# A change to a kernel

A Trainium2 kernel in raw Bass. Each change is traced through the code before it is run; then its result is given, and at the end why.

## The inputs

The reference program's inputs, by name, type and shape:

~~~text
L0_attn_x: float32 [4, 1024, 128]
L0_attn_ln_gamma: float32 [128]
L0_attn_ln_beta: float32 [128]
L0_attn_w_qkv: float32 [128, 384]
L0_attn_b_qkv: float32 [384]
L0_attn_w_out: float32 [128, 128]
L0_attn_b_out: float32 [128]
L0_ffn_Wg_s: float32 [256, 128]
L0_ffn_Wu_s: float32 [256, 128]
L0_ffn_Wd_s: float32 [128, 256]
L0_ffn_Wg: float32 [8, 256, 128]
L0_ffn_Wu: float32 [8, 256, 128]
L0_ffn_Wd: float32 [8, 128, 256]
L0_ffn_Wr: float32 [8, 128]
L0_ffn_rb: float32 [8]
L1_attn_Wq: float32 [2048, 128]
L1_attn_Wk: float32 [2048, 128]
L1_attn_Wv: float32 [2048, 128]
L1_attn_Wo: float32 [128, 2048]
L1_attn_lambda_q1: float32 [8, 128]
L1_attn_lambda_k1: float32 [8, 128]
L1_attn_lambda_q2: float32 [8, 128]
L1_attn_lambda_k2: float32 [8, 128]
L1_attn_rms_scale: float32 [256]
L1_ffn_w_gate: float32 [352, 128]
L1_ffn_w_up: float32 [352, 128]
L1_ffn_w_down: float32 [128, 352]
~~~

## The kernel

This version passes the check below. Parts that the changes do not touch are left out, as marked.

~~~python
import math
from contextlib import ExitStack
import concourse.bass as bass
from concourse import mybir
ALU = mybir.AluOpType
ACT = mybir.ActivationFunctionType
AX = mybir.AxisListType.X
F32 = mybir.dt.float32
F32R = mybir.dt.float32r
I32 = mybir.dt.int32
B, T, C = 4, 1024, 128
NT = T // 128
# ... lines 13 to 17 left out
    def now(self):
        return (self, self.n)
def flat(waits):
    if isinstance(waits, list):
        return [t for w in waits for t in flat(w)]
    return [] if waits is None else [waits]
class Lane:
    def __init__(self):
        self.items, self.seen = [], {}
    def put(self, fn, waits=None, inc=None, by=1):
        for sem, value in flat(waits):
            if self.seen.get(sem, 0) < value:
                self.seen[sem] = value
                self.items.append((None, sem, value))
        self.items.append((fn, inc, by))
        if inc is not None:
            inc.n += by
            return inc.now()
        return None
    def play(self, eng):
        for fn, sem, value in self.items:
# ... lines 39 to 44 left out
class Ring:
    def __init__(self, slots):
        self.slots, self.free, self.i = slots, [None] * len(slots), 0
    def take(self):
        k = self.i % len(self.slots)
        self.i += 1
        return k, self.slots[k], self.free[k]
# ... lines 52 to 54 left out
        self.pe, self.act, self.dve, self.pool, self.sp = (Lane() for _ in range(5))
        self.count = 0
    def sem(self, name):
        return Sem(self.ctx.enter_context(self.nc.semaphore(name)))
    def at(self, name, shape, dt, offset):
        return self.nc.alloc_sbuf_tensor_at(name, shape, dt, offset=offset)
def layer0_attention(pg, io, g, following=()):
    nc, pe, act, dve, pool, sp = pg.nc, pg.pe, pg.act, pg.dve, pg.pool, pg.sp
    P, xres, ident, xn = g.P, g.xres, g.ident, g.xn
    SCALE = float(8.0 ** -0.5)
    NU = 4 * B
    top = g.free_from
    def sb(name, shape, dt=F32):
        nonlocal top
        n = 4
        for d in shape[1:]:
            n *= d
        t = pg.at(name, shape, dt, top)
        top += (n + 31) // 32 * 32
        g.high = max(g.high, top)
        return t
    Kp, Qs = [None] * 3, [None] * 3
    for i in (1, 2):
        Kp[i] = sb(f"a_Kp{i}", [128, 4, T], F32R)
        Qs[i] = sb(f"a_Qs{i}", [128, T], F32R)
# ... lines 80 to 83 left out
    hn = sb("a_hn", [128, NT, 128])
# ... lines 85 to 89 left out
    Kp[0] = sb("a_Kp0", [128, 4, T], F32R)
    Qs[0] = sb("a_Qs0", [128, T], F32R)
    PT = [[sb(f"a_PT{j}_{i}", [128, T]) for i in range(2)] for j in range(4)]
    Vp = [sb(f"a_Vp{i}", [128, NT * 144 + 32]) for i in range(2)]
# ... lines 94 to 96 left out
    Oa = sb("a_Oa", [128, NT, 128])
    Oc = sb("a_Oc", [128, T])
    wo = sb("a_wo", [128, 128])
    bqk = sb("a_bqk", [128, 2, 4])
    msk = sb("a_msk", [128, 2])
    gb = sb("a_gb", [128, 2])
# ... lines 103 to 113 stand in the diff
    s_z = pg.sem("a_z")
    s_hT = pg.sem("a_hT_pe")
    s_hTa = pg.sem("a_hT_act")
    s_hh = pg.sem("a_hh")
# ... lines 118 to 122 left out
    s_qs = pg.sem("a_qs")
    s_kd = [pg.sem(f"a_kdma{i}") for i in range(3)]
    s_mm = pg.sem("a_max_pe")
    s_mx = pg.sem("a_max_dve")
# ... lines 127 to 132 stand in the diff
    s_pv = pg.sem("a_pv")
    s_oe = pg.sem("a_oe")
    s_ot = pg.sem("a_ot_pe")
    s_rc = pg.sem("a_rc")
# ... lines 137 to 141 left out
    s_xn = pg.sem("a_xn")
    for dst, src in ((wqk[:, :, :, :], io["wqk"]), (wv[:, :], io["wv"]), (wo[:, :], io["wo0"]),
                     (bqk[:, :, :], io["bqk"]), (msk[:, :], io["msk"]), (gb[:, :], io["gb"]),
                     (bvo[:, :, :], io["bvo"].broadcast_to([128, 2, 128]))):
        t_w = sp.put(lambda e, dst=dst, src=src: e.dma_start(dst, src), inc=s_w, by=16)
    for i in range(3):
        t_kz = pool.put(lambda e, i=i: e.memset(Kp[i][:, :, :].bitcast(F32), 0.0), inc=s_z)
    for i in range(2):
        t_vz = pool.put(lambda e, i=i: e.memset(Vp[i][:, :], 1.0), inc=s_z)
    t = dve.put(lambda e: e.tensor_copy(wqkh[:, :, :, :], wqk[:, :, :, :]), [t_w], inc=s_ws)
    t_ws = dve.put(lambda e: e.tensor_tensor(wqkl[:, :, :, :], wqk[:, :, :, :],
# ... lines 153 to 173 stand in the diff
            tt = pe.put(lambda e, i=i: e.transpose(ps[:, 128 * i:128 * i + 128], hn[:, 4 * c + i, :], ident),
                        [fr, t_hn[b]], inc=s_hT if i == 3 else None)
        t_tr[b] = tt
        cs = slice(512 * c, 512 * c + 512)
        ta = act.put(lambda e: e.activation(hT[:, cs], ps, ACT.Identity, bias=gb[:, 1:2], scale=gb[:, 0:1]),
                     [tt, t_w, t_V.get(b - 1), t_hh.get((b - 1, c))], inc=s_hTa)
        ring.free[k] = ta
        t1 = dve.put(lambda e: e.tensor_copy(hTh[b % 2][:, cs], hT[:, cs]), [ta, hfree.get(b - 2)], inc=s_hh)
        t_hh[b, c] = dve.put(lambda e: e.tensor_tensor(hTl[b % 2][:, cs], hT[:, cs],
                                                       hTh[b % 2][:, cs].bitcast(F32), ALU.subtract),
                             [t1], inc=s_hh)
        t_hT[b] = ta
    def values(b, r):
        k, ps, fr = ring.take()
        for i in range(4):
            tt = pe.put(lambda e, i=i: e.matmul(ps[:, 128 * i:128 * i + 128],
                                                hT[:, (4 * r + i) * 128:(4 * r + i + 1) * 128], wv[:, :],
                                                start=True, stop=True),
                        [fr, t_hT[b], t_w], inc=s_v if i == 3 else None)
        dst = Vp[b % 2][:, 0:NT * 144].rearrange("p (t h d) -> p t h d", t=NT, d=9)[:, 4 * r:4 * r + 4, :, 0:8]
        src = ps.rearrange("p (t h d) -> p t h d", t=4, d=8)
        bv = bvo[:, 0, :].rearrange("p (h d) -> p h d", d=8)
        for i in range(4):
            td = dve.put(lambda e, i=i: e.tensor_tensor(dst[:, i], src[:, i], bv, ALU.add),
                         [tt, t_vz, t_pv.get((4 * b - 5, 7))], inc=s_vd)
        ring.free[k] = td
        t_V[b] = td
    t_Q, t_K = {}, {}
    t_pv, t_st, t_m = {}, {}, {}
    tqr = Ring([0, 1])
    def project(u, w, c):
        b, gr = divmod(u, 4)
        k, ps, fr = ring.take()
# ... lines 207 to 213 left out
        q, _, _ = tqr.take()
        ta = act.put(lambda e: e.activation(tq[q][:, :], ps, ACT.Identity, bias=bqk[:, w, gr:gr + 1]),
                     [tt, tqr.free[q]], inc=s_tq)
        ring.free[k] = ta
        tp = pool.put(lambda e: e.tensor_scalar(th[q][:, :].bitcast(F32R), tq[q][:, :], 1.0, 0.0,
                                                ALU.mult, ALU.add), [ta], inc=s_th)
        dst = Qs[u % 3] if w == 0 else Kc[u % 2]
        before = [t_st.get(u - 3)] if w == 0 else [s_kd[(u - 2) % 3].now() if u >= 2 else None]
        td = dve.put(lambda e: e.scalar_tensor_tensor(out=dst[:, cs], in0=th[q][:, :], scalar=msk[:, w:w + 1],
                                                      in1=tq[q][:, :], op0=ALU.mult, op1=ALU.add),
                     [tp, *before], inc=s_qs)
        tqr.free[q] = td
# ... lines 226 to 233 left out
    def maxima(u, t, j, half):
        k, ps, fr = ring.take()
        tt = pe.put(lambda e: e.matmul(ps, Qs[u % 3][:, 128 * t:128 * t + 128],
                                       Kp[u % 3][:, j, 512 * half:512 * half + 512], start=True, stop=True),
                    [fr, t_Q[u, 0], t_Q[u, 1], t_K[u]], inc=s_mm)
        ring.free[k] = dve.put(lambda e: e.tensor_reduce(mx2[u % 2][:, 8 * j + t, half:half + 1], ps, AX, ALU.max),
                               [tt, t_m.get((u - 2, "nm"))], inc=s_mx)
    def maxima_row1(u):
        t_m[u, "nm"] = dve.put(lambda e: e.tensor_reduce(nm[u % 2][:, :], mx2[u % 2][:, :, :], AX, ALU.max, negate=True),
                               [s_mx.now(), t_m.get((u - 2, "pe"))], inc=s_nm)
    def maxima_row2(u):
# ... lines 245 to 269 stand in the diff
        for j in range(4):
            at = 144 * kt + 9 * (4 * gr + j)
# ... lines 272 to 281 stand in the diff
                                 [tt, t_ot.get((u - 1, c))], inc=s_oe)
    t_ot, t_on = {}, {}
    t_oc = {}
    def divide(u, r):
        gr = u % 4
        b = u // 4
        k, ps, fr = ring.take()
# ... lines 289 to 294 left out
        t1 = dve.put(lambda e: e.reciprocal(rc[r][:, :, :], v[:, :, :, 8]), [tt], inc=s_rc)
        dst = Oa[:, 4 * r:4 * r + 4, 32 * gr:32 * gr + 32].rearrange("p t (j d) -> p t j d", j=4)
        td = dve.put(lambda e: e.tensor_tensor(dst, v[:, :, :, 0:8],
                                               rc[r][:, :, :].unsqueeze(3).to_broadcast([128, 4, 4, 8]), ALU.mult),
                     [t1, t_oc.get((b - 1, r))], inc=s_on)
        ring.free[k] = td
        t_on[u, r] = td
    t_oca, t_op = {}, {}
    def turn_o(b, r):
        k, ps, fr = ring.take()
# ... lines 305 to 310 left out
    def out_project(b, r):
        k, ps, fr = ring.take()
        for i in range(4):
            tt = pe.put(lambda e, i=i: e.matmul(ps[:, 128 * i:128 * i + 128],
                                                Oc[:, (4 * r + i) * 128:(4 * r + i + 1) * 128], wo[:, :],
                                                start=True, stop=True),
                        [fr, t_oca[b, r], t_w], inc=s_op if i == 3 else None)
        t_op[b, r] = tt
        xs = xres[:, 8 * b + 4 * r:8 * b + 4 * r + 4, :].rearrange("p t c -> p (t c)")
        g.t_x1[b, r] = ring.free[k] = dve.put(lambda e: e.tensor_tensor(xs, ps, xs, ALU.add),
# ... lines 321 to 365 stand in the diff
    for s in range(8 * NU + 8 + DELTA + 1 + 1):
# ... lines 367 to 388 stand in the diff
    LAG = 3
    def __init__(self, pg, io, g):
        self.pg, self.io, self.g = pg, io, g
        top = g.free_from
        def sb(name, shape, dt=F32):
            nonlocal top
            n = 4
            for d in shape[1:]:
                n *= d
            t = pg.at("b_" + name, shape, dt, top)
            top += (n + 31) // 32 * 32
            g.high = max(g.high, top)
            return t
# ... lines 402 to 421 left out
        self.xn = g.xn
# ... lines 423 to 429 left out
        self.cwd = pg.nc.dram_tensor("cw_scratch", [B, 2, 8, 4, 128], F32).ap()
# ... lines 431 to 436 left out
        self.t_w, self.t_xh, self.t_x, self.t_rp, self.t_xTpe, self.t_cw = {}, {}, {}, {}, {}, {}
        self.t_xuse, self.t_cwuse = {}, {}
        self.t_scr = None
    def small_weights(self):
        pg, io = self.pg, self.io
# ... lines 442 to 448 left out
        self.t_wr = pg.dve.put(lambda e: e.tensor_tensor(self.wrl[:, :], self.wr[:, :], self.wrh[:, :].bitcast(F32),
                                                         ALU.subtract), [t], inc=self.s["wsplit"])
    def load(self, n):
        self.t_w[n] = self.pg.sp.put(lambda e: e.dma_start(self.stg[n % 3][:, :], self.io["moe"][n]),
                                     [self.t_w.get((n - 3, "s")), *self.g.a_early_free()],
                                     inc=self.s["stg"][n % 3], by=16)
    def split(self, n):
        dve = self.pg.dve
        t = dve.put(lambda e: e.tensor_copy(self.wh[:, n, :], self.stg[n % 3][:, :]), [self.t_w[n]],
                    inc=self.s["wsplit"])
# ... lines 459 to 471 stand in the diff
        for i in range(4):
            tt = pe.put(lambda e, i=i: e.transpose(ps[:, 128 * i:128 * i + 128], self.xn[:, 4 * c + i, :], g.ident),
                        [fr, self.t_n], inc=self.s["xT_pe"] if i == 3 else None)
        g.t_xn.append(tt)
        cs = slice(512 * c, 512 * c + 512)
        ta = act.put(lambda e: e.activation(self.xh[b % 2][:, cs], ps, ACT.Copy),
                     [tt, self.t_xuse.get(b - 2), *(g.a_early_free() if b == 0 else ())], inc=self.s["xh"])
        g.ring.free[k] = self.t_x[b, c] = dve.put(
            lambda e: e.tensor_tensor(self.xl[b % 2][:, cs], ps, self.xh[b % 2][:, cs].bitcast(F32), ALU.subtract),
            [ta, self.t_xuse.get(b - 2)], inc=self.s["xl"])
    def route(self, b, c):
        pe, dve, g = self.pg.pe, self.pg.dve, self.g
        k, ps, fr = g.ring.take()
# ... lines 485 to 491 left out
        g.ring.free[k] = self.t_rp[b, c] = dve.put(lambda e: e.tensor_tensor(
            self.rt[0][:, 4 * c:4 * c + 4, :], ps[:, 0:32].rearrange("p (t x) -> p t x", t=4),
            self.rb[:, :].unsqueeze(1).to_broadcast([128, 4, 8]), ALU.add), [tt], inc=self.s["r"])
    def choose(self, b):
        dve, act = self.pg.dve, self.pg.act
        R, M = [r[:, :, :] for r in self.rt], [m[:, :, :] for m in self.r1]
        W8 = self.w8[:, :].unsqueeze(1).to_broadcast([128, NT, 8])
        wide = [m.to_broadcast([128, NT, 8]) for m in M]
        ta = act.put(lambda e: e.activation(R[1], R[0], ACT.Exp, scale=-1.0), [self.t_rp[b, 1]], inc=self.s["r_act"])
# ... lines 501 to 516 left out
    def spread(self, b):
        pe, act, sp, g = self.pg.pe, self.pg.act, self.pg.sp, self.g
        k, ps, fr = g.ring.take()
        self.t_cw[b] = tt = pe.put(lambda e: e.transpose(ps[0:64, 0:128], self.rt[5][:, :, :].rearrange("p t x -> p (t x)"),
                                                         g.ident), [fr, self.t_c], inc=self.s["cw_pe"])
        g.ring.free[k] = ta = act.put(lambda e: e.activation(self.cwT[:, :], ps[0:64, 0:128], ACT.Copy),
                                      [tt, self.t_scr], inc=self.s["cw_act"])
        for t in range(NT):
            self.t_scr = sp.put(lambda e, t=t: e.dma_start(self.cwd[b, t // 4, :, t % 4, :],
                                                           self.cwT[8 * t:8 * t + 8, :]),
                                [ta], inc=self.s["cwd"], by=16)
    def load_cw(self, b, c):
        self.t_cw[b, c] = self.pg.sp.put(lambda e: e.dma_start(
            self.cwB[c][:, :, :].rearrange("p x q -> p (x q)"),
            self.cwd[b, c].rearrange("x t q -> (x t q)").unsqueeze(0).to_broadcast([128, 4096])),
            [self.t_scr, self.t_cwuse.get((b - 1, c)), *(self.g.a_free() if b == 0 else ())],
            inc=self.s["cwb"][c], by=16)
    def run(self, tail=(), extra=()):
# ... lines 535 to 546 stand in the diff
        t_yT, t_tr = {}, {}
        t_dnl = {}
        def item(n):
            q, m = divmod(n, 2 * NE)
            b, c, x, i = q // 2, q % 2, m // 2, m % 2
            cs = slice(512 * c, 512 * c + 512)
            k, (pg_, pu), fr = pairs.take()
            passes = ((self.wh, self.xh), (self.wl, self.xh), (self.wh, self.xl))
            for half, ps, s in ((0, pg_, self.s["gate"]), (256, pu, self.s["up"])):
# ... lines 556 to 563 left out
            ta = act.put(lambda e: e.activation(self.sg[n % 3][:, :], pg_, ACT.Silu), [tg, t_hf.get(n - 3), *fence],
# ... lines 565 to 591 left out
        def finish(q):
# ... lines 593 to 598 left out
            t_tr[q] = tt
            xs = g.xres[:, 8 * b + 4 * c:8 * b + 4 * c + 4, :].rearrange("p t c -> p (t c)")
            g.ring.free[k] = g.t_x2[b, c] = dve.put(lambda e: e.tensor_tensor(xs, ps, xs, ALU.add), [tt],
                                                    inc=self.s["add"])
        N = 2 * B * 2 * NE
        hooks = {}
        for k, (fn, a) in enumerate(tail):
            hooks.setdefault(k + 1, []).append((fn, a))
        for q in range(2 * B):
            hooks.setdefault((q + 1) * 2 * NE + self.LAG + 1, []).append((finish, (q,)))
# ... lines 609 to 615 stand in the diff
            hooks.setdefault(n, []).append((fn, a))
        for n in range(N + self.LAG + 2):
            if n < N:
                item(n)
            if 0 <= n - self.LAG < N:
                down(n - self.LAG)
            for fn, a in hooks.get(n, ()):
                fn(*a)
        g.b_free = lambda: [t_dn[N - 1], g.t_x2[B - 1, 1], t_tr[2 * B - 1], t_hf[N - 1], t_h[N - 1], self.s["sc"].now(),
# ... lines 625 to 638 stand in the diff
        self.pg, self.io, self.g = pg, io, g
        top = at_w
        def sb(name, shape, dt=F32):
            nonlocal top
            n = 4
            for d in shape[1:]:
                n *= d
            t = pg.at("c_" + name, shape, dt, top)
            top += (n + 31) // 32 * 32
            g.high = max(g.high, top)
            return t
        self.mh = sb("mh", [128, 8, 256], F32R)
# ... lines 651 to 660 left out
        self.ld = sb("ld", [8, 1])
# ... lines 662 to 670 left out
        self.P = [[sb(f"P{s}_{i}", [128, T]) for i in range(4)] for s in range(2)]
# ... lines 672 to 674 left out
        self.t1 = [sb(f"T{i}", [128, 2, T], F32R) for i in range(2)]
# ... lines 676 to 692 left out
        self.t_ws, self.t_w, self.t_wpe = {}, {}, {}
        self.t_x, self.t_xk, self.t_T, self.t_S, self.t_xuse = {}, {}, {}, {}, {}
        self.t_xkuse = None
    def small(self):
        pg, io = self.pg, self.io
        sp, dve, act, pe = pg.sp, pg.dve, pg.act, pg.pe
# ... lines 699 to 712 left out
        pg, g = self.pg, self.g
        k, ps, fr = g.ring.take()
        t = pg.pe.put(lambda e: e.matmul(ps[:, 0:8], self.lam[:, 1, :], self.dg[:, :], start=True, stop=True),
                      [fr, self.t_dg], inc=self.s["lam_pe"])
        g.ring.free[k] = self.t_nlam = pg.act.put(
            lambda e: e.activation(self.nlam[:, :], ps[:, 0:8], ACT.Copy, scale=-1.0), [t], inc=self.s["lmn"])
    def load(self, h):
        self.t_w[h, "l"] = self.pg.sp.put(lambda e: e.dma_start(self.stg[h % 2][:, :, :], self.io["cw"][h]),
                                          [self.t_wpe.get(h - 2), self.t_w.get((h - 2, "v")), self.first()],
                                          inc=self.s["stg"][h % 2], by=16)
    def scale(self, h):
# ... lines 724 to 728 left out
    def fold(self, h):
        pe, act, dve, g = self.pg.pe, self.pg.act, self.pg.dve, self.g
        k, ps, fr = g.ring.take()
# ... lines 732 to 741 left out
        t1 = act.put(lambda e: e.activation(self.mh[:, h, :], ps[:, 0:256], ACT.Copy, scale=f), [tt, self.first()],
                     inc=self.s["wma"])
        t2 = act.put(lambda e: e.activation(self.gh[:, h, 256:384], ps[:, 256:384], ACT.Copy), [tt], inc=self.s["wma"])
        t3 = act.put(lambda e: e.activation(self.gh[:, h, 0:256], w[:, 8:10, :].rearrange("p a b -> p (a b)"),
                                            ACT.Copy), [self.t_w[h, "l"]], inc=self.s["wma"])
        dve.put(lambda e: e.scalar_tensor_tensor(out=self.ml[:, h, :], in0=ps[:, 0:256], scalar=f,
                                                 in1=self.mh[:, h, :].bitcast(F32), op0=ALU.mult, op1=ALU.subtract),
                [t2, self.first()], inc=self.s["wm"])
        g.ring.free[k] = dve.put(lambda e: e.tensor_tensor(self.gl[:, h, 256:384], ps[:, 256:384],
                                                           self.gh[:, h, 256:384].bitcast(F32), ALU.subtract),
                                 [t2], inc=self.s["wm"])
        self.t_w[h, "v"] = dve.put(lambda e: e.tensor_tensor(
# ... lines 754 to 766 stand in the diff
        xth, xtl = self.X[b % 2]
        for i in range(4):
            tt = pe.put(lambda e, i=i: e.transpose(ps[:, 128 * i:128 * i + 128], g.xn[:, 4 * c + i, :], g.ident),
                        [fr, self.t_n], inc=self.s["xT_pe"] if i == 3 else None)
        cs = slice(512 * c, 512 * c + 512)
        before = [self.t_xuse.get(b - 2), self.fence0() if b == 0 else self.fence1()]
        ta = act.put(lambda e: e.activation(xth[:, cs], ps, ACT.Copy), [tt, *before], inc=self.s["xT"])
        g.ring.free[k] = self.t_x[b, c] = dve.put(
            lambda e: e.tensor_tensor(xtl[:, cs], ps, xth[:, cs].bitcast(F32), ALU.subtract), [ta, *before],
            inc=self.s["xTl"])
        g.t_xn.append(tt)
    def keep_x(self, b):
        act, dve, g = self.pg.act, self.pg.dve, self.g
        xv = g.xn[:, :, :].rearrange("p t d -> p (t d)")
        before = [self.t_n, self.t_xkuse, self.fence0() if b == 0 else []]
        for c in range(2):
            cs = slice(512 * c, 512 * c + 512)
            tk = act.put(lambda e, cs=cs: e.activation(self.xkh[:, cs], xv[:, cs], ACT.Copy), before, inc=self.s["xk"])
            td = dve.put(lambda e, cs=cs: e.tensor_tensor(self.xkl[:, cs], xv[:, cs], self.xkh[:, cs].bitcast(F32),
# ... lines 786 to 788 left out
    def project(self, u, s, c):
# ... lines 790 to 792 left out
        k, ps, fr = g.ring.take()
# ... lines 794 to 798 left out
        before = [self.t_S.get((u - 1, 4 * c + 3)), self.fence_t()]
        ta = act.put(lambda e: e.activation(self.t1[0][:, s, cs], ps, ACT.Copy), [tt, *before], inc=self.s["T"])
        g.ring.free[k] = self.t_T[u, s, c] = dve.put(
            lambda e: e.tensor_tensor(self.t1[1][:, s, cs], ps, self.t1[0][:, s, cs].bitcast(F32), ALU.subtract),
            [ta, *before], inc=self.s["Tl"])
    def run(self, extra=()):
        pg, g = self.pg, self.g
# ... lines 806 to 811 left out
        slots.free = [bank[0], bank[2]]
        Yb = PS[:, 6, 0:256]
        turns = Ring([PS[:, 4, :], PS[:, 5, :]])
        turns.free = [bank[4], bank[4]]
        P, X = self.P, self.X
        t_nm, t_ex, t_cc, t_D, t_tr, t_dl, t_dh = {}, {}, {}, {}, {}, {}, {}
# ... lines 818 to 909 left out
        def factor(u):
            F, s1, q = self.ff[u % 2], self.sm[u % 2][:, 0, :], self.ssq[u % 2]
            ta = dve.put(lambda e: e.scalar_tensor_tensor(out=F[:, 0, :], in0=s1, scalar=1e-5, in1=s1, op0=ALU.mult,
# ... lines 913 to 918 left out
        def add(u):
            b = u // 8
            F = self.ff[u % 2]
# ... lines 922 to 929 left out
        hooks, todo = {}, {}
        def hook(n, fn, *a):
            hooks.setdefault(n, []).append((fn, a))
        for u in range(8 * B):
            if u:
                hook(8 * u - 4, self.project, u, 0, 0)
                hook(8 * u - 3, self.project, u, 1, 0)
                hook(8 * u, self.project, u, 0, 1)
                hook(8 * u + 1, self.project, u, 1, 1)
            hook(8 * u + 15, factor, u)
# ... lines 940 to 946 stand in the diff
        for n in range(NTAU + 18):
            for s in range(2):
                if 3 <= n < NTAU + 3:
# ... lines 950 to 959 left out
                    exponent(n, s)
                if s and 7 <= n < NTAU + 7:
                    output(n - 7)
# ... lines 963 to 969 stand in the diff
            n = 40 + 8 * h
# ... lines 971 to 977 stand in the diff
NF = 352
class Ffn:
    def __init__(self, pg, io, g):
        self.pg, self.io, self.g = pg, io, g
        top = g.gap1
        def sb(name, shape, dt=F32):
            nonlocal top
            n = 4
            for d in shape[1:]:
                n *= d
            t = pg.at("d_" + name, shape, dt, top)
            top += (n + 31) // 32 * 32
            return t
        def tiles(i):
            return dict(tn=sb(f"tn{i}", [128, NF]), tc=sb(f"tc{i}", [128, NF]), h=sb(f"h{i}", [128, NF]),
                        xh=sb(f"xh{i}", [128, 128], F32R), xl=sb(f"xl{i}", [128, 128], F32R),
                        hT=sb(f"hT{i}", [128, 3, 128]), mx=small[2 * i], sc=small[2 * i + 1])
# ... lines 995 to 1015 left out
        mx, sc, rs = S["mx"][r, 0:nb], S["sc"][r, 0:nb], S["mx"][r, 0:nb]
# ... lines 1017 to 1030 left out
    def weights(self, k):
        pg, g = self.pg, self.g
        pe, act, dve, sp = pg.pe, pg.act, pg.dve, pg.sp
# ... lines 1034 to 1042 left out
        elif k < 4:
# ... lines 1044 to 1046 left out
            _, fin = self.quant(v, r, 16, 1, v, [self.t_w, self.fence()])
# ... lines 1048 to 1053 left out
            src = ps[:, 0:2 * r].rearrange("p (j r) -> p j r", j=2)
            dst = [w[:, :, 128 * t:128 * t + r] for w in (self.wh, self.wl)]
            ta = act.put(lambda e: e.activation(dst[0], src, ACT.Copy), [tt, self.fence()], inc=self.s["wth"])
            g.ring.free[kk] = self.t_wgu = dve.put(
                lambda e: e.tensor_tensor(dst[1], src, dst[0].bitcast(F32), ALU.subtract), [ta], inc=self.s["wtl"])
        else:
            v = self.S[0]["h"][:, :]
            _, fin = self.quant(v, 128, 22, 0, v, [self.t_w])
            tq = fin()
            self.t_wd = self.turn_h_into(0, self.wd, tq, [])
    def turn_h_into(self, i, dst, ready, before):
        pe, act, g = self.pg.pe, self.pg.act, self.g
        k, ps, fr = g.ring.take()
        for j in range(3):
            r = min(128, NF - 128 * j)
            tt = pe.put(lambda e, j=j, r=r: e.transpose(ps[0:r, 128 * j:128 * j + 128],
                                                        self.S[i]["h"][:, 128 * j:128 * j + r], g.ident),
                        [fr, ready], inc=self.s["h_pe"] if j == 2 else None)
        self.t[i, "h_pe"] = tt
        act.put(lambda e: e.activation(dst[:, 0:2, :].rearrange("p j q -> p (j q)"), ps[:, 0:256], ACT.Copy),
                [tt, before], inc=self.s["hT"])
# ... lines 1075 to 1088 stand in the diff
        i = t % 2
        S, tk = self.S[i], self.t
        x = g.xn[:, t, :]
        if k == 0:
            _, self.fin[i] = self.quant(x, 128, 8, i, x, [self.t_n])
        elif k == 1:
# ... lines 1095 to 1097 left out
            g.t_xn.append(tt)
            ta = act.put(lambda e: e.activation(S["xh"][:, :], ps[:, 0:128], ACT.Copy), [tt, tk.get((i, "gu"))],
# ... lines 1100 to 1122 left out
        elif k == 7:
            kk, ps, fr = g.ring.take()
            for j in range(3):
                r = min(128, NF - 128 * j)
                tt = pe.put(lambda e, j=j, r=r: e.matmul(ps[:, 0:128], S["hT"][0:r, j, :], self.wd[0:r, j, :],
                                                         start=(j == 0), stop=(j == 2)),
                            [fr, tk[i, "hT"], self.t_wd], inc=self.s["dn"] if j == 2 else None)
            tk[i, "dn"] = tt
            xs = g.xres[:, 8 * b + t, :]
            g.ring.free[kk] = ta = dve.put(lambda e: e.tensor_tensor(xs, ps[:, 0:128], xs, ALU.add), [tt],
                                           inc=self.s["add"])
            sp.put(lambda e: e.dma_start(self.out[b, 128 * t:128 * t + 128, :], xs), [ta], inc=self.s["out"], by=16)
    def in_attention(self):
        self.fin = {}
# ... lines 1137 to 1150 stand in the diff
    pass
def build(nc, io, out, upto=4):
    with ExitStack() as ctx:
        pg = Prog(nc, ctx)
        g = Ctx()
        g.P = ctx.enter_context(nc.psum_tensor("P", [128, 8, 512], F32))
        base = nc._sbuf_addr_for_side(None) if False else 16512
        off = base
        def sb(name, shape, dt=F32):
            nonlocal off
            n = 4
            for d in shape[1:]:
                n *= d
            t = pg.at(name, shape, dt, off)
            off += (n + 31) // 32 * 32
            return t
        g.xres = sb("xres", [128, 4 * NT, 128])
        ident_t = sb("ident", [128, 128])
        g.ident = ident_t[:, :]
        g.st = sb("ln_st", [128, NT, 6])
        g.mv = sb("ln_mv", [128, NT, 2])
        g.ve = sb("ln_ve", [128, NT])
        g.rs = sb("ln_rs", [128, NT])
        g.mh = sb("ln_mh", [128, NT])
        g.xn = sb("xn", [128, NT, 128])
        g.free_from = g.high = off
        g.t_x, g.t_x1, g.t_x2, g.t_x3, g.t_x4, g.t_xn = {}, {}, {}, {}, {}, []
        pe, act, dve, pool, sp = pg.pe, pg.act, pg.dve, pg.pool, pg.sp
        s_id = pg.sem("id")
        s_x = [pg.sem(f"x{b}") for b in range(B)]
        for b in range(B):
            g.t_x[b] = sp.put(lambda e, b=b: e.dma_start(
                g.xres[:, 8 * b:8 * b + 8, :], io["x"][b].rearrange("(t p) c -> p t c", p=128)), inc=s_x[b], by=16)
            if b == 0:
                t_id = sp.put(lambda e: e.dma_start(ident_t[:, :], io["ident"]), inc=s_id, by=16)
        s_mh = pg.sem("mh")
        t_mh = dve.put(lambda e: e.memset(g.mh[:, :], -0.5), inc=s_mh)
# ... lines 1188 to 1210 stand in the diff
        moe = Moe(pg, io, g)
        tail = layer0_attention(pg, io, g, moe.ahead() if upto > 1 else ())
        done = g.t_x1
        if upto == 1:
            for fn, a in tail:
                fn(*a)
        else:
            moe.spread(0)
            moe.load_cw(0, 0)
            moe.load_cw(0, 1)
# ... lines 1221 to 1228 left out
            done = g.t_x2
            if att:
# ... lines 1231 to 1234 left out
                done = g.t_x3
                if ffn:
                    ffn.rest()
                    done = None
        s_out = pg.sem("out") if done else ffn.s["out"]
# ... lines 1240 to 1250 left out
def layouts(inputs):
# ... lines 1252 to 1259 left out
    bqk = np.zeros((2, 4, 4, 32), f)
    for s in range(2):
        ws = w[:, 128 * s:128 * s + 128].reshape(128, 4, 4, 8)
        bs = bb[128 * s:128 * s + 128].reshape(4, 4, 8)
# ... lines 1264 to 1270 stand in the diff
    msk[:, 8:16, 0] = -1.0
    msk[:, 16:24, 1] = -1.0
    h["msk"] = msk.reshape(128, 2)
    h["wv"] = np.ascontiguousarray(w[:, 256:384])
    h["wo0"] = a["L0_attn_w_out"]
    h["gb"] = np.stack([a["L0_attn_ln_gamma"], a["L0_attn_ln_beta"]], 1)
    h["bvo"] = np.stack([bb[256:384], a["L0_attn_b_out"]])[None]
# ... lines 1278 to 1310 left out
~~~

## The check

Each version is built for the chip and then run in the instruction-level simulator with its race detector on. The run must end, and the outputs must be finite and agree with the reference within bounds. A version can fail by a data race, a semaphore race, a deadlock, NaN or inf, wrong values, a read of memory that it has not written, or a refusal by the build. The simulator fills memory that was never written with NaN and refuses most reads of bytes that still belong to an earlier tile.

## Change 1, to the kernel above

~~~diff
--- before.py
+++ after.py
@@ -103,11 +103,10 @@
     bvo = sb("a_bvo", [128, 2, 128])
     mx2 = [sb(f"a_mx{i}", [128, 32, 2]) for i in range(2)]
     nm = [sb(f"a_nm{i}", [128, 32]) for i in range(2)]
-    mT = [sb(f"a_mT{i}", [32, 128], F32R) for i in range(2)]
+    mT = [sb(f"a_mT{i}", [32, 2, 128], F32R) for i in range(2)]
     rc = [sb(f"a_rc{i}", [128, 4, 4]) for i in range(2)]
-    st = [P[:, 2 * i:2 * i + 2, :] for i in range(2)]
-    st_ring = Ring(st)
-    ring = g.ring = Ring([P[:, 6, :], P[:, 7, :]])
+    st_ring = Ring([P[:, i, :] for i in range(3)])
+    ring = g.ring = Ring([P[:, i, :] for i in (3, 6, 7)])
     O = [P[:, 4, :], P[:, 5, :]]
     s_w = pg.sem("a_w")
     s_ws = pg.sem("a_ws")
@@ -127,6 +126,7 @@
     s_nm = pg.sem("a_nm")
     s_mt = pg.sem("a_mt_pe")
     s_ma = pg.sem("a_mt_act")
+    s_ml = pg.sem("a_mt_dve")
     s_md = [pg.sem(f"a_mdma{i}") for i in range(3)]
     s_st = pg.sem("a_st")
     s_ex = pg.sem("a_exp")
@@ -153,21 +153,17 @@
                                              wqkh[:, :, :, :].bitcast(F32), ALU.subtract), [t], inc=s_ws)
     hfree = {}
     t_hT, t_hh, t_V, t_xadd = {}, {}, {}, {}
-    def norm1(b):
-        g.ln_stats(xres[:, 8 * b:8 * b + 8, :], [g.t_x[b]])
-    def norm2(b):
-        ts = [g.ln_apply(xres[:, 8 * b:8 * b + 8, :], xn, [t_hn.get(b - 1), t_xadd.get(b - 1)])]
-        t1 = pool.put(lambda e: e.tensor_tensor(xres[:, 8 * b:8 * b + 8, :], xres[:, 8 * b:8 * b + 8, :],
-                                                xn[:, :, :], ALU.add), ts, inc=s_xn)
+    t_n2, t_hn, t_tr = {}, {}, {}
+    xb = lambda b: xres[:, 8 * b:8 * b + 8, :]
+    def residual(b, t):
+        t_n2[b] = t
+        t1 = pool.put(lambda e: e.tensor_tensor(xb(b), xb(b), xn[:, :, :], ALU.add), [t], inc=s_xn)
         t_xadd[b] = pool.put(lambda e: e.tensor_tensor(
-            xres[:, 8 * b:8 * b + 8, :], xres[:, 8 * b:8 * b + 8, :],
-            bvo[:, 1, :].unsqueeze(1).to_broadcast([128, 8, 128]), ALU.add), [t1, t_w], inc=s_xn)
-        t_n2[b] = ts[0]
-    t_n2, t_hn, t_tr = {}, {}, {}
-    def norm3(b):
-        g.ln_stats(xn[:, :, :], [t_n2[b]])
-    def norm4(b):
-        t_hn[b] = g.ln_apply(xn[:, :, :], hn, [t_tr.get(b - 1)])
+            xb(b), xb(b), bvo[:, 1, :].unsqueeze(1).to_broadcast([128, 8, 128]), ALU.add), [t1, t_w], inc=s_xn)
+    def norms(b):
+        return (g.ln(xb(b), xn, lambda: g.t_x[b], lambda: [t_hn.get(b - 1), t_xadd.get(b - 1)],
+                     lambda t: residual(b, t)) +
+                g.ln(xn, hn, lambda: t_n2[b], lambda: t_tr.get(b - 1), lambda t: t_hn.update({b: t})))
     def turn_h(b, c):
         k, ps, fr = ring.take()
         for i in range(4):
@@ -245,25 +241,27 @@
         k, ps, fr = ring.take()
         t_m[u, "pe"] = pe.put(lambda e: e.transpose(ps[0:32, 0:128], nm[u % 2][:, :], ident),
                               [fr, t_m[u, "nm"]], inc=s_mt)
-        ring.free[k] = act.put(lambda e: e.activation(mT[u % 2][:, :], ps[0:32, 0:128], ACT.Copy),
-                               [t_m[u, "pe"], s_md[(u - 2) % 3].now() if u >= 2 else None], inc=s_ma)
+        m = mT[u % 2]
+        ta = act.put(lambda e: e.activation(m[:, 0, :], ps[0:32, 0:128], ACT.Copy),
+                     [t_m[u, "pe"], s_md[(u - 2) % 3].now() if u >= 2 else None], inc=s_ma)
+        ring.free[k] = td = dve.put(lambda e: e.tensor_tensor(m[:, 1, :], ps[0:32, 0:128], m[:, 0, :].bitcast(F32),
+                                                              ALU.subtract), [ta], inc=s_ml)
         for j in range(4):
-            t_m[u] = sp.put(lambda e, j=j: e.dma_start(
-                Qs[u % 3][32 * j + 24:32 * j + 25, :].bitcast(F32).rearrange("p (t q) -> p t q", t=8),
-                mT[u % 2][8 * j:8 * j + 8, :].bitcast(F32)),
-                [s_ma.now(), s_mm.now()], inc=s_md[u % 3], by=16)
+            for r in range(2):
+                t_m[u] = sp.put(lambda e, j=j, r=r: e.dma_start(
+                    Qs[u % 3][32 * j + 24 + r:32 * j + 25 + r, :].bitcast(F32).rearrange("p (t q) -> p t q", t=8),
+                    m[8 * j:8 * j + 8, r, :].bitcast(F32)),
+                    [td, s_mm.now()], inc=s_md[u % 3], by=16)
     pfree = {}
     t_e = {}
-    def scores(u, kt, j):
+    def scores(u, kt, j, c):
         k, ps, fr = st_ring.take()
-        for c in range(2):
-            tt = pe.put(lambda e, c=c: e.matmul(ps[:, c, :], Kp[u % 3][:, j, 128 * kt:128 * kt + 128],
-                                                Qs[u % 3][:, 512 * c:512 * c + 512], start=True, stop=True),
-                        [fr, t_m[u]], inc=s_st if c == 1 else None)
-        t_st[u] = tt
-        t_e[j, kt % 2] = st_ring.free[k] = act.put(
-            lambda e: e.activation(PT[j][kt % 2][:, :].rearrange("p (c q) -> p c q", c=2), ps, ACT.Exp, scale=SCALE),
-            [tt, pfree.get(kt % 2)], inc=s_ex)
+        t_st[u] = tt = pe.put(lambda e: e.matmul(ps, Kp[u % 3][:, j, 128 * kt:128 * kt + 128],
+                                                 Qs[u % 3][:, 512 * c:512 * c + 512], start=True, stop=True),
+                              [fr, t_m[u]], inc=s_st)
+        t_e[j, kt % 2, c] = st_ring.free[k] = act.put(
+            lambda e: e.activation(PT[j][kt % 2][:, 512 * c:512 * c + 512], ps, ACT.Exp, scale=SCALE),
+            [tt, pfree.get((kt % 2, c))], inc=s_ex)
     t_oe = {}
     def sums(u, kt, c):
         b, gr = divmod(u, 4)
@@ -272,10 +270,9 @@
             tt = pe.put(lambda e, j=j, at=at: e.matmul(O[c][32 * j:32 * j + 32, :], Vp[b % 2][:, at:at + 32],
                                                        PT[j][kt % 2][:, 512 * c:512 * c + 512],
                                                        start=(kt == 0), stop=(kt == 7)),
-                        [t_e[j, kt % 2], t_V[b], t_oe.get((u - 1, c))], inc=s_pv if j == 3 else None)
+                        [t_e[j, kt % 2, c], t_V[b], t_oe.get((u - 1, c))], inc=s_pv if j == 3 else None)
         t_pv[u, kt] = tt
-        if c == 1:
-            pfree[kt % 2] = tt
+        pfree[kt % 2, c] = tt
         if kt == 7:
             cs = slice(512 * c, 512 * c + 512)
             t_oe[u, c] = act.put(lambda e: e.activation(OT[:, cs], O[c], ACT.Copy),
@@ -321,45 +318,40 @@
                                               [tt, t_xadd[b]], inc=s_ad)
     DELTA = 1
     hooks = {}
-    def hook(s, pos, fn, *a):
-        hooks.setdefault((s, pos), []).append((fn, a))
-    for f in (norm1, norm2, norm3, norm4):
-        f(0)
+    def hook(s, slot, fn, *a):
+        hooks.setdefault((s + slot // 8, slot % 8), []).append((fn, a))
+    for f in norms(0):
+        f()
     for c in range(2):
         turn_h(0, c)
-    for c in range(2):
-        values(0, c)
     for w in (1, 0):
         for c in range(2):
             project(0, w, c)
+    for c in range(2):
+        hook(1 + c, 3, values, 0, c)
     for u in range(NU):
         b, gr = divmod(u, 4)
         s0 = 8 * u
         if gr == 2 and b + 1 < B:
-            hook(s0 + 0, 3, norm1, b + 1)
-            hook(s0 + 1, 3, norm2, b + 1)
-            hook(s0 + 2, 3, norm3, b + 1)
-            hook(s0 + 3, 3, norm4, b + 1)
-            hook(s0 + 4, 3, turn_h, b + 1, 0)
-            hook(s0 + 5, 3, turn_h, b + 1, 1)
-            hook(s0 + 6, 3, values, b + 1, 0)
-            hook(s0 + 7, 3, values, b + 1, 1)
+            for i, f in enumerate(norms(b + 1)):
+                hook(s0, 2 * i + 6 * (i // 10), f)
+            hook(s0 + 6, 3, turn_h, b + 1, 0)
+            hook(s0 + 7, 3, turn_h, b + 1, 1)
+            hook(s0 + 8, 3, values, b + 1, 0)
+            hook(s0 + 9, 3, values, b + 1, 1)
         if u + 1 < NU:
             for i, (w, c) in enumerate(((1, 0), (1, 1), (0, 0), (0, 1))):
                 hook(s0 + 2 + i, 1, project, u + 1, w, c)
-        hook(s0 + 7, 4, maxima_row1, u)
+        hook(s0 + 7, 7, maxima_row1, u)
         hook(s0 + 8, 0, maxima_row2, u)
         e0 = s0 + 8 + DELTA
-        hook(e0 + 9, 0, divide, u, 0)
-        hook(e0 + 9, 2, divide, u, 1)
+        hook(e0 + 9, 1, divide, u, 0)
+        hook(e0 + 9, 5, divide, u, 1)
         if gr == 3:
-            hook(e0 + 10, 1, turn_o, b, 0)
-            hook(e0 + 10, 2, turn_o, b, 1)
-            hook(e0 + 11, 1, out_project, b, 0)
-            hook(e0 + 11, 2, out_project, b, 1)
-    def run(s, pos):
-        for fn, a in hooks.get((s, pos), ()):
-            fn(*a)
+            hook(e0 + 10, 2, turn_o, b, 0)
+            hook(e0 + 10, 5, turn_o, b, 1)
+            hook(e0 + 11, 2, out_project, b, 0)
+            hook(e0 + 11, 5, out_project, b, 1)
     g.a_early_free = lambda: [t_st[13], t_st[14], hfree[3], t_V[3], t_xadd[3], t_tr[3], s_kd[1].now(),
                               s_kd[0].now(), s_kd[2].now()]
     nxt = iter(following)
@@ -367,22 +359,21 @@
         um, tm = divmod(s, 8)
         ue, ke = divmod(s - 8 - DELTA, 8)
         up, kp = divmod(s - 9 - DELTA, 8)
-        for j in range(4):
+        for i in range(8):
+            if um < NU:
+                maxima(um, tm, i // 2, i % 2)
             if 0 <= ue < NU:
-                scores(ue, ke, j)
-            if um < NU:
-                maxima(um, tm, j, 0)
-            if j % 2 and 0 <= up < NU:
-                sums(up, kp, j // 2)
-            if um < NU:
-                maxima(um, tm, j, 1)
-            run(s, j)
-        run(s, 4)
-        if ue == NU - 1:
-            for fn in next(nxt, ()):
-                fn()
+                scores(ue, ke, i % 4, i // 4)
+            if i in (1, 5) and 0 <= up < NU:
+                sums(up, kp, i // 4)
+            for fn, a in hooks.get((s, i), ()):
+                fn(*a)
+            if ue == NU - 1:
+                for fn in next(nxt, ()):
+                    fn()
     g.a_free = lambda: [t_oe[NU - 1, 0], t_oe[NU - 1, 1], t_st[NU - 1], s_ad.now(), s_rc.now()]
-    g.st_free = list(st_ring.free)
+    g.bank_free = {0: st_ring.free[0], 1: st_ring.free[1], 2: st_ring.free[2], 4: t_oe[NU - 1, 0],
+                   5: t_oe[NU - 1, 1]}
     return [fn_a for k in sorted(hooks) if k[0] > s for fn_a in hooks[k]]
 NE, NI = 9, 256
 class Moe:
@@ -459,13 +450,12 @@
         self.t_w[n, "s"] = dve.put(lambda e: e.tensor_tensor(self.wl[:, n, :], self.stg[n % 3][:, :],
                                                              self.wh[:, n, :].bitcast(F32), ALU.subtract),
                                    [t], inc=self.s["wsplit"])
-    def norm1(self, b):
+    def norm(self, b):
         g = self.g
-        g.ln_stats(g.xres[:, 8 * b:8 * b + 8, :], [g.t_x1[b, 0], g.t_x1[b, 1]])
-    def norm2(self, b):
-        g = self.g
-        self.t_n = g.ln_apply(g.xres[:, 8 * b:8 * b + 8, :], self.xn, [g.t_xn, *g.a_early_free()])
-        g.t_xn = []
+        def done(t):
+            self.t_n, g.t_xn = t, []
+        return [(f, ()) for f in g.ln(g.xres[:, 8 * b:8 * b + 8, :], g.xn, lambda: [g.t_x1[b, 0], g.t_x1[b, 1]],
+                                      lambda: [g.t_xn, g.a_early_free()], done)]
     def turn_x(self, b, c):
         pe, act, dve, g = self.pg.pe, self.pg.act, self.pg.dve, self.g
         k, ps, fr = g.ring.take()
@@ -535,12 +525,12 @@
         pg, g = self.pg, self.g
         pe, act, dve, pool = pg.pe, pg.act, pg.dve, pg.pool
         P = g.P
-        free6 = g.ring.free[(0)]
-        free7 = g.ring.free[1]
+        free3, free6, free7 = g.ring.free
         tail = list(tail)
         g.ring.slots, g.ring.free, g.ring.i = [P[:, 7, :]], [free7], 0
         pairs = Ring([(P[:, 2 * i, :], P[:, 2 * i + 1, :]) for i in range(3)])
-        pairs.free = [[g.st_free[0]], [g.st_free[1]], g.a_free()[:2]]
+        f = g.bank_free
+        pairs.free = [[f[0], f[1]], [f[2], free3], [f[4], f[5]]]
         Y = P[:, 6, :]
         fence = g.a_free()
         t_gu, t_h, t_dn, t_hf = {}, {}, {}, {}
@@ -609,7 +599,7 @@
         for b in range(1, B):
             n0 = (b - 1) * 4 * NE + 8
             for k, (fn, a) in enumerate(self.prepare(b)):
-                hooks.setdefault(n0 + 2 * k, []).append((fn, a))
+                hooks.setdefault(n0 - 4 + k if k < 10 else n0 - 12 + 2 * k, []).append((fn, a))
             hooks.setdefault(4 * NE * (b - 1) + 24, []).append((self.load_cw, (b, 0)))
             hooks.setdefault(4 * NE * b + 1, []).append((self.load_cw, (b, 1)))
         for n, fn, a in extra:
@@ -625,14 +615,20 @@
                             self.s["r"].now(), self.s["cw_act"].now(), self.s["cwd"].now()]
         g.bank_free = {6: t_yT[2 * B - 1], 7: g.ring.free[0], 0: pairs.free[0], 2: pairs.free[1], 4: pairs.free[2]}
     def prepare(self, b):
-        return [(self.norm1, (b,)), (self.norm2, (b,)), (self.turn_x, (b, 0)), (self.turn_x, (b, 1)),
+        return self.norm(b) + [(self.turn_x, (b, 0)), (self.turn_x, (b, 1)),
                 (self.route, (b, 0)), (self.route, (b, 1)), (self.choose, (b,)), (self.spread, (b,))]
     def ahead(self):
-        p = [lambda fn=fn, a=a: fn(*a) for fn, a in self.prepare(0)]
-        ld, spl = [lambda n=n: self.load(n) for n in range(NE)], [lambda n=n: self.split(n) for n in range(NE)]
-        return [[self.small_weights, *ld[:3], p[0]], [spl[0], ld[3], p[1]], [spl[1], ld[4], p[2]],
-                [spl[2], ld[5], p[3]], [spl[3], ld[6], p[4], p[5]], [spl[4], ld[7], p[6]],
-                [spl[5], ld[8]], [spl[6], spl[7], spl[8]]]
+        p = [lambda fn=fn, a=a: fn(*a) for fn, a in self.prepare(0)[:-1]]
+        out = [[] for _ in range(64)]
+        out[0].append(self.small_weights)
+        for n in range(NE):
+            out[max(0, 6 * n - 10)].append(lambda n=n: self.load(n))
+            out[8 + 6 * n].append(lambda n=n: self.split(n))
+        for i, f in enumerate(p[:10]):
+            out[1 + 2 * i].append(f)
+        for i, f in enumerate(p[10:]):
+            out[27 + 7 * i].append(f)
+        return out
 LI = 0.8 - 0.6 * math.exp(-0.3)
 class Diff:
     def __init__(self, pg, io, g, at_w, at_x0, at_t, at_rest, at_end):
@@ -754,13 +750,12 @@
             self.gl[:, h, 0:256], w[:, 8:10, :].rearrange("p a b -> p (a b)"),
             self.gh[:, h, 0:256].bitcast(F32), ALU.subtract), [t3], inc=self.s["wm"])
         self.t_w[h] = self.t_w[h, "v"]
-    def norm1(self, b):
+    def norm(self, b):
         g = self.g
-        g.ln_stats(g.xres[:, 8 * b:8 * b + 8, :], [g.t_x2[b, 0], g.t_x2[b, 1]])
-    def norm2(self, b):
-        g = self.g
-        self.t_n = g.ln_apply(g.xres[:, 8 * b:8 * b + 8, :], g.xn, g.t_xn)
-        g.t_xn = []
+        def done(t):
+            self.t_n, g.t_xn = t, []
+        return [(f, ()) for f in g.ln(g.xres[:, 8 * b:8 * b + 8, :], g.xn, lambda: [g.t_x2[b, 0], g.t_x2[b, 1]],
+                                      lambda: g.t_xn, done)]
     def turn_x(self, b, c):
         pe, act, dve, g = self.pg.pe, self.pg.act, self.pg.dve, self.g
         k, ps, fr = g.ring.take()
@@ -940,7 +935,7 @@
             hook(8 * u + 16, add, u)
         for b in range(1, B):
             for k, (fn, a) in enumerate(self.prepare(b)):
-                hook(64 * b - 14 + 2 * k, fn, *a)
+                hook(64 * b - 18 + k, fn, *a)
             hook(64 * b + 4.5, self.keep_x, b)
         for n, fn, a in extra:
             hook(n, fn, *a)
@@ -963,7 +958,7 @@
                 for fn, a in hooks.get(n + s / 2, ()):
                     fn(*a)
     def prepare(self, b):
-        return [(self.norm1, (b,)), (self.norm2, (b,)), (self.turn_x, (b, 0)), (self.turn_x, (b, 1))]
+        return self.norm(b) + [(self.turn_x, (b, 0)), (self.turn_x, (b, 1))]
     def in_moe(self):
         out = [(20, self.small, ()), (22, self.small2, ())]
         for h in range(8):
@@ -971,7 +966,7 @@
             out += [(n - 12, self.load, (h,)), (n, self.scale, (h,)), (n + 2, self.fold, (h,))]
         n = 4 * NE * B - 14
         for k, (fn, a) in enumerate(self.prepare(0)):
-            out.append((n + 2 * k, fn, a))
+            out.append((n - 4 + k, fn, a))
         out += [(n + 13, self.keep_x, (0,)), (n + 8, self.project, (0, 0, 0)), (n + 9, self.project, (0, 1, 0)),
                 (n + 11, self.project, (0, 0, 1)), (n + 12, self.project, (0, 1, 1))]
         return sorted(out, key=lambda o: o[0])
@@ -1075,14 +1070,11 @@
         g.ring.free[k] = t = act.put(lambda e: e.activation(dst[0:96, 2, :], ps[0:96, 256:384], ACT.Copy), [tt],
                                      inc=self.s["hT"])
         return t
-    def norm(self, b, part):
+    def norm(self, b):
         g = self.g
-        x = g.xres[:, 8 * b:8 * b + 8, :]
-        if part == 0:
-            g.ln_stats(x, [g.t_x3[b]])
-        else:
-            self.t_n = g.ln_apply(x, g.xn, g.t_xn)
-            g.t_xn = []
+        def done(t):
+            self.t_n, g.t_xn = t, []
+        return [(f, ()) for f in g.ln(g.xres[:, 8 * b:8 * b + 8, :], g.xn, lambda: g.t_x3[b], lambda: g.t_xn, done)]
     def stage(self, b, t, k):
         pg, g = self.pg, self.g
         pe, act, dve, sp = pg.pe, pg.act, pg.dve, pg.sp
@@ -1137,14 +1129,14 @@
         out = [(12 + 3 * k, self.weights, (k,)) for k in range(5)]
         for b in range(B - 1):
             n = 64 * (b + 1) + 14
-            out += [(n, self.norm, (b, 0)), (n + 1, self.norm, (b, 1))]
-            out += self.tiles(b, n + 2)
+            out += [(n - 6 + k / 2, fn, a) for k, (fn, a) in enumerate(self.norm(b))]
+            out += self.tiles(b, n)
         return sorted(out, key=lambda o: o[0])
     def tiles(self, b, n):
         return [(n + 4 * t + k, self.stage, (b, t, k)) for t in range(8) for k in (0, 1, 2, 4, 6, 7)]
     def rest(self):
-        self.norm(B - 1, 0)
-        self.norm(B - 1, 1)
+        for fn, a in self.norm(B - 1):
+            fn(*a)
         for _, fn, a in sorted(self.tiles(B - 1, 0), key=lambda o: o[0]):
             fn(*a)
 class Ctx:
@@ -1188,23 +1180,28 @@
         s_ln, s_ln2, s_rs = pg.sem("ln"), pg.sem("ln_apply"), pg.sem("ln_rs")
         g.t_rs = None
         g.t_lnrd = None
-        def ln_stats(src, ready):
-            for t in range(NT):
-                tk = dve.put(lambda e, t=t: e.bn_stats(g.st[:, t, :], src[:, t, :]), ready, inc=s_ln)
-            for t in range(NT):
-                ta = dve.put(lambda e, t=t: e.bn_aggr(g.mv[:, t, :], g.st[:, t, :]), [tk], inc=s_ln)
-            tv = dve.put(lambda e: e.tensor_scalar(g.ve[:, :], g.mv[:, :, 1], 1e-5, None, ALU.add),
-                         [ta, g.t_rs], inc=s_ln)
-            g.t_rs = pool.put(lambda e: e.tensor_tensor(g.rs[:, :], g.ve[:, :], g.mh[:, :], ALU.pow),
-                              [tv, t_mh, g.t_lnrd], inc=s_rs)
-        def ln_apply(src, dst, before=()):
-            for t in range(NT):
-                tk = dve.put(lambda e, t=t: e.tensor_scalar(dst[:, t, :], src[:, t, :], g.mv[:, t, 0:1],
-                                                            g.rs[:, t:t + 1], ALU.subtract, ALU.mult),
-                             [g.t_rs, *before], inc=s_ln2)
-            g.t_lnrd = tk
-            return tk
-        g.ln_stats, g.ln_apply = ln_stats, ln_apply
+        def ln(src, dst, ready, before, done):
+            def stats(k):
+                for t in (2 * k, 2 * k + 1):
+                    g.t_st = dve.put(lambda e, t=t: e.bn_stats(g.st[:, t, :], src[:, t, :]), [ready()], inc=s_ln)
+            def gather(k):
+                for t in range(4 * k, 4 * k + 4):
+                    ta = dve.put(lambda e, t=t: e.bn_aggr(g.mv[:, t, :], g.st[:, t, :]), [g.t_st, g.t_lnrd],
+                                 inc=s_ln)
+                if k == 1:
+                    tv = dve.put(lambda e: e.tensor_scalar(g.ve[:, :], g.mv[:, :, 1], 1e-5, None, ALU.add),
+                                 [ta, g.t_rs], inc=s_ln)
+                    g.t_rs = pool.put(lambda e: e.tensor_tensor(g.rs[:, :], g.ve[:, :], g.mh[:, :], ALU.pow),
+                                      [tv, t_mh, g.t_lnrd], inc=s_rs)
+            def apply(k):
+                for t in (2 * k, 2 * k + 1):
+                    g.t_lnrd = dve.put(lambda e, t=t: e.tensor_scalar(
+                        dst[:, t, :], src[:, t, :], g.mv[:, t, 0:1], g.rs[:, t:t + 1], ALU.subtract, ALU.mult),
+                        [g.t_rs, before()], inc=s_ln2)
+                if k == 3:
+                    done(g.t_lnrd)
+            return [lambda f=f, k=k: f(k) for f, n in ((stats, 4), (gather, 2), (apply, 4)) for k in range(n)]
+        g.ln = ln
         pe.seen[s_id] = 16
         pe.items.append((None, s_id, 16))
         g.a_early = A_EARLY
@@ -1264,7 +1261,7 @@
         for r in range(3):
             wqk[:, s, :, :, 8 * r:8 * r + 8] = ws
             bqk[s, :, :, 8 * r:8 * r + 8] = bs
-    bqk[1, :, :, 24] = 1.0
+    bqk[1, :, :, 24:26] = 1.0
     h["wqk"] = wqk.reshape(128, 2, 4, 128)
     h["bqk"] = np.ascontiguousarray(bqk.reshape(2, 4, 128).transpose(2, 0, 1))
     msk = np.zeros((4, 32, 2), f)
~~~

### Trace

1. Inventory, in the diff's order.
- `mT` becomes `[32, 2, 128]`; `st_ring` holds banks 0-2, `ring` holds banks 3, 6, 7, and `O` stays on 4 and 5.
- New semaphore `s_ml`.
- `norm1`..`norm4` become `residual` and `norms(b)`, built on `g.ln`.
- `maxima_row2` splits the maximum into two rows and issues eight DMAs on `s_md[u % 3]`.
- `scores` works per half; `t_e` and `pfree` gain an index `c`.
- Layer-0 hooks are re-slotted to eight per step, with new end-state `g.bank_free`.
- Moe: `norm`, bank hand-over, hook positions of `prepare(b)`, `prepare` of 16 entries, `ahead` of 64 slots.
- Diff and Ffn: `norm` split in ten, hooks moved.
- `ln_stats`/`ln_apply` become `ln`; `bqk[1, :, :, 24:26] = 1.0`.

2. `mT` and row 2. Is the low part legal and ordered? `m[:, 1, :]` is `ps[0:32, 0:128]` minus `m[:, 0, :]`: one PSUM input and one SBUF input, which the Trainium skill allows for VectorE. It waits `[ta]`, so the ACT and DVE reads of the bank are serial, and `ring.free[k] = td` covers both. Slot reuse: ACT waits `s_md[(u - 2) % 3].now()`, which counts all eight DMAs of u-2, and DVE follows ACT. The DMAs wait `[td, s_mm.now()]`; `t_m[u]` is the eighth ticket, worth the full count. Row 25 meets a 1.0 from `bqk[1, :, :, 24:26]`, and Q's row 25 is zero during `maxima`. The Kp copy lines are left out.

3. `scores`/`sums`. At step s, `sums` treats kt = ke-1 and `scores` writes parity ke%2, so `t_e[j, kt % 2, c]` is still the previous step's. `pfree[(kt % 2, c)]` is from kt-2, put one step earlier. At ke = 0 of the next unit the parity still alternates, as 8 is even. `t_pv[u, kt]` ends with the c=1 ticket, and matmuls complete in program order. That ordering holds.

4. Layer-0 hooks, u=2, s0=16. The twenty norm pieces occupy slots 0..18 and 26..44, ending at step 21 slot 4; `turn_h` stands at steps 22 and 23, `values(1, .)` at 24 and 25. `sums` of u=4 first needs `t_V[1]` at step 42. `values(b+1)` needs `t_pv[4b-1, 7]`, put at step 32b+9, before 32b+24. `row1` at slot 7 of step s0+7 follows the last `maxima`; `row2` comes at s0+8; `scores` of u begins at s0+9. Each dictionary entry exists when read, in the printed code.

5. `ln`. `gather` waits `g.t_st` and `g.t_lnrd`, so `g.mv` is not rewritten before the old apply ends. `tv` waits `ta` and the pool's `g.t_rs`; the pool waits `tv` and `g.t_lnrd`; `apply` waits `g.t_rs`. The two norms of one batch run in sequence, and `t_n2[b]` is set by `done` at piece 9 before piece 10 uses it.

6. `ahead`. There are 64 slots for the eight steps with ue = 15. `split(n-3)` and `load(n)` share slot 6n-10; iteration n-3 appended first, so split precedes load. Norm pieces are at 1..19, then turns, routes and choose at 27, 34, 41, 48, 55. `[:-1]` drops `spread`, which `build` calls as `moe.spread(0)` before `moe.load_cw(0, 0)`. Batch 0 is consistent.

7. Bank hand-over. `free3, free6, free7` come from the three-slot ring; `pairs.free` lists banks 0+1, 2+3, 4+5 with their last readers. `t_oe[15, .]` is put at step 137, inside the range up to 138.

8. Moe hooks for b >= 1. `prepare(b)` now has ten norm pieces, two `turn_x`, two `route`, `choose` and `spread`: indices 0..15. The position is `n0 - 4 + k if k < 10 else n0 - 12 + 2 * k`, with `n0 = (b - 1) * 4 * NE + 8` and 4*NE = 36. For b=1, n0 = 8: norm at 4..13, `turn_x` at 16 and 18, `route` at 20 and 22, `choose` at 24, `spread` at 8 - 12 + 30 = 26. In the old code `spread` was k=7, at 8 + 14 = 22.

9. Does the consumer still come after `spread`? The unchanged line is `hooks.setdefault(4 * NE * (b - 1) + 24, []).append((self.load_cw, (b, 0)))`: position 24 for b=1, 60 for b=2, 96 for b=3. `spread` is at 26, 62, 98. So `load_cw(b, 0)` is put on SP two positions before `spread(b)`. Its waits are `[self.t_scr, self.t_cwuse.get((b - 1, c)), ...]`; at n=24 `self.t_scr` is still the ticket from `spread(0)`, already satisfied. Nothing makes it wait for the eight DMAs that fill `cwd[1, ...]`.

10. Consequence. `cwd` is the DRAM scratch `cw_scratch`, and `cwd[b, t // 4, ...]` is written only in `spread(b)`. SP plays its lane in order: the read of `cwd[1, 0]` is issued first, and the writes come later, each also waiting `ta` of `spread(1)`, hence the whole route-choose chain. The read therefore meets bytes that nothing has written, which the simulator holds as NaN. `cwB[0]` would then carry NaN into the items of batch 1, first half. There is a second fault: the later write waits only `ta`, not the read, and the Trainium skill says two DMAs on one queue are not ordered, so this is also an unordered pair. `load_cw(b, 1)` at 36b+1 = 37 follows `spread` and is fine.

11. Remaining places. Diff puts prepare(b) at 64b-18..64b-7, before `keep_x` at 64b+4.5. Ffn norm starts at 64(b+1)+8, the same key as `add` of unit 8b+7, which was hooked earlier and so runs first; tiles start after its last piece at +12.5. Neither shows a fault in printed lines.

12. Weighing. Every wait names a ticket put earlier, so no deadlock is expected. The certain fault is step 9: on every schedule the load of `cwd[1, 0]` precedes its writes in SP order. The unwritten read is met first; the race with the later write and the NaN downstream follow from it. The forecast is a failure by a read of never-written memory.

Verdict before the run: it reads memory that it has not written, or goes out of bounds (chance of passing: 4 in 100).

### Result

The version produced NaN or inf.

~~~text
NonfiniteError: cw_scratch has 524288 nan elements, 100%
~~~

## Trying a fix

Step 9 found this fault. The 524288 NaN elements in `cw_scratch` are the broadcast read of `load_cw(1, 0)`, 128 partitions by 4096, wholly unwritten, hence 100%. The load must be emitted after `spread(b)`; delaying it keeps the spaced norm pieces, and `load_cw(b, 1)` is already later.

~~~diff
--- before.py
+++ after.py
@@ -601,5 +601,5 @@
             for k, (fn, a) in enumerate(self.prepare(b)):
                 hooks.setdefault(n0 - 4 + k if k < 10 else n0 - 12 + 2 * k, []).append((fn, a))
-            hooks.setdefault(4 * NE * (b - 1) + 24, []).append((self.load_cw, (b, 0)))
+            hooks.setdefault(4 * NE * (b - 1) + 27, []).append((self.load_cw, (b, 0)))
             hooks.setdefault(4 * NE * b + 1, []).append((self.load_cw, (b, 1)))
         for n, fn, a in extra:
~~~

With `spread` at 26, 62 and 98, the loads at 27, 63 and 99 find `self.t_scr` set to the new batch's eighth DMA, so they wait for all its writes. The first items of those batches stand at 36, 72 and 108, still later. No memory or semaphore is added, and every wait names an earlier ticket. The remaining risk is a later fault in the moved Diff or Ffn hooks, which the NaN may have hidden. Chance of passing: 88 in 100.

The patched version passed the check.

The run confirms that the moved line closes the fault and that no later one shows in the simulator; the patched version was not run on a chip. The patch cures it: `load_cw(b, 0)` now takes the ticket of `spread(b)`. It keeps the whole change and gives up three hook positions of the load's head start. The message names only `cw_scratch`, so the batch and half come from the positions, not from it. The lines that read `cwB` and set `t_cwuse` are left out, so for them the try's claim that every wait names an earlier ticket rests on the pass.

## Why change 1 failed

The rule comes from the code: `load_cw` waits on the ticket that `self.t_scr` holds when it is called. Before the change `spread` was k = 7 at 8 + 14 = 22, ahead of the load. A chip would be harmed too: the load is issued ahead of the writes and could bring what the scratch held before into `cwB[0]`, since the ticket of an earlier `spread` does not order it after them.

The trace in hindsight. The forecast was right in cause; the check reported the read of unwritten scratch as NaN, not under the label that the verdict named. Steps 8 and 9 decided it, and they hold.

The second fault of step 10 was not reported by the run. Its ground is put too broadly: within one ring a later write does come after an earlier read, but nothing is ordered across the engines over which these DMAs may be spread. In the patched version the load comes after `spread` and waits on its ticket.

NaN reaching `cwB[0]` and the batch 1 items was not shown, since the message names the scratch. Step 2 rested on left-out lines for the Kp copy and for Q's zero row 25. The pass of the patched version leaves no fault shown in steps 2 to 7 and 11 under the simulator.

To carry over. When a change lengthens or re-spaces a list whose entries are placed by index, recompute the positions of its producers and compare them with every consumer that is placed by its own formula, since a ticket stored in an attribute is the one from the last call made so far.
